# A change to a kernel

A Trainium2 kernel in raw Bass. Each change is traced through the code before it is run; then its result is given, and at the end why.

## The inputs

The reference program's inputs, by name, type and shape:

~~~text
L0_attn_x: float32 [8, 256, 256]
L0_attn_Wqkv: float32 [256, 768]
L0_attn_bqkv: float32 [768]
L0_attn_Wout: float32 [256, 256]
L0_attn_bout: float32 [256]
L0_attn_slopes: float32 [16]
L0_ffn_gate_w: float32 [64, 256]
L0_ffn_w_gate: float32 [64, 96, 256]
L0_ffn_w_up: float32 [64, 96, 256]
L0_ffn_w_down: float32 [64, 256, 96]
L1_attn_slope_rate: float32 [16, 1, 1]
L1_attn_w_qkv: float32 [6144, 256]
L1_attn_w_gate: float32 [2048, 256]
L1_attn_w_out: float32 [256, 2048]
L1_attn_norm_w: float32 [2048]
L1_ffn_w_gate: float32 [1024, 256]
L1_ffn_w_up: float32 [1024, 256]
L1_ffn_w_down: float32 [256, 1024]
~~~

## The kernel

This version passes the check below. Parts that the changes do not touch are left out, as marked.

~~~python
from contextlib import ExitStack
import numpy as np
import concourse.bass as bass
from concourse import mybir
F32 = mybir.dt.float32
F32R = mybir.dt.float32r
BF16 = mybir.dt.bfloat16
I32 = mybir.dt.int32
U32 = mybir.dt.uint32
ALU = mybir.AluOpType
ACT = mybir.ActivationFunctionType
AX = mybir.AxisListType.X
P = 128
NB, SEQ, D = 8, 256, 256
T = NB * SEQ
TB = SEQ // P
DC = D // P
H0, HD0 = 16, 16
G0 = 4
NG = H0 // G0
E, TOPK, FE = 64, 8, 96
CAP = 2 * T * TOPK // E
CT = CAP // P
H1, HD1 = 16, 128
C1 = H1 * HD1
FH = 1024
HJ = FH // P
EPS_LN, EPS_RMS = 1e-5, 1e-6
LOWEST = -3.0e38
VG = C1 // 512
HW, FW = DC * 3 * HD1, DC * 2 * P
OUT_SPLIT = H1 - 2
RING = 4
LAYER0_R_WORDS = 2 * DC * SEQ + 2 * DC * 3 * D
HQ = P // (2 * HD0)
ROW_FILLS = 2 * (CAP // 2) // (H1 * SEQ // D)
# ... lines 37 to 39 left out
EXPERT_WORDS = 2 * (DC * 2 * FE + D) + 4 * CT * D + 2 * CAP
EXPERT_R_WORDS = 4 * (DC * 2 * FE + D) + 4 * DC * CAP + 4 * CAP
W1_WORDS = DC * C1 * 4 + H1 * D + 3 * HJ * D
W1_PIECES = E // 2
DROPPED = 65536.0
SENDS = 4
COMBINE_FROM = E - TOPK + 3
CONSTS = {}
# ... lines 48 to 52 left out
NCONST = _at
def shape_constants():
    p = np.arange(P)[:, None]
    i = np.arange(SEQ)[None, :]
    c = np.zeros((P, NCONST), np.float32)
    def put(name, a):
        c[:, CONSTS[name][0]:CONSTS[name][1]] = a
# ... lines 60 to 67 left out
    def __init__(self, eng, sem, per, turn):
        self.eng, self.sem, self.per, self.base, self.n = eng, sem, per, turn * per, 0
    def done(self, ins):
        ins.then_inc(self.sem, 1)
        self.n += 1
    def settled(self, alone=None):
        self.eng.wait_ge(self.sem, self.base + self.n)
        if alone is not None:
            self.eng.sem_inc(alone, 1)
    def end(self):
        assert self.n == self.per, (self.n, self.per)
def build(nc, x, consts, ids, w0, b0qk, b0v, w0out, b0out, slopes0, gatew, moe_in, moe_down,
          slopes1, w1, norm1, identity, out,
          xhat_rows, slot_ids, y_rows):
    with ExitStack() as ctx:
        def sb(name, shape, dt=F32):
            return ctx.enter_context(nc.sbuf_tensor(name, shape, dt))
        def sem(name):
            return ctx.enter_context(nc.semaphore(name))
        bank = [ctx.enter_context(nc.psum_tensor(f"bank{i}", [P, 512], F32)) for i in range(8)]
        X = sb("X", [P, T // P, D])
# ... lines 89 to 91 left out
        nslope = sb("nslope", [P, H0 + H1])
        D1 = sb("D1", [P, H1, SEQ])
        W1 = sb("W1", [P, W1_WORDS])
        nrm = sb("nrm", [P, H1])
        SLOT = sb("SLOT", [P, NB, TB * TOPK], I32)
        WGT = sb("WGT", [P, NB, TB * TOPK])
# ... lines 98 to 128 left out
        def stage(*tensors):
            with ExitStack() as own:
                takes = [region(own.enter_context(nc.sbuf_tensor(name, [P, words], dt)))
                         for name, words, dt in tensors]
            return takes if len(takes) > 1 else takes[0]
# ... lines 134 to 136 left out
        WF = take([HJ, FW + D])
        def out_weights(h):
            return W1h[:, h + 2, HW:] if h < OUT_SPLIT else WF[:, h - OUT_SPLIT, FW:]
# ... lines 140 to 144 left out
        PX = [take_s([DC, HQ, 2, SEQ]) for _ in range(2)]
        PJ = [take([HQ, DC, 2, P]) for _ in range(2)]
        cst = take([NCONST])
        def const(name):
            a, b = CONSTS[name]
            return cst[:, a:b]
# ... lines 151 to 154 left out
        GW = take([DC, E])
# ... lines 156 to 184 left out
        WE = DC * 2 * FE
# ... lines 186 to 193 left out
        xh3 = take([TB, D])
        Whi1, Wlo1 = ([take_r([DC * 512], F32R) for _ in range(2)] for _ in range(2))
        x3hi, x3lo, x4hi, x4lo = (take_r([DC, SEQ], F32R) for _ in range(4))
        qkD = [take([2, SEQ]) for _ in range(2)]
        vD = take([TB, C1])
        PD = [take([3, P]) for _ in range(2)]
        sgF = [p.rearrange("p a b -> p (a b)")[:, 0:SEQ] for p in PD]
        gD = [take([SEQ]) for _ in range(2)]
        ghi, glo = ([take_r([SEQ], F32R) for _ in range(2)] for _ in range(2))
        sq = [take([SEQ]) for _ in range(2)]
        ssq = take([SEQ])
        x3 = take([TB, D])
        xh4 = xh3
        NAMES = """
        x_first x_loaded ident_loaded consts_loaded small_loaded w0_loaded w0o_loaded norm_loaded nslope_ready decay0_exp
        decay1_exp decay0_ready decay1_ready bf_ready cleared_v half_ready
        a_w0hi a_w0lo a_xlo a_bqz
        a_xhat a_xT_ps a_xT a_q_ps a_k_ps a_v_ps a_q a_k a_v a_sc_ps a_prob a_pv_ps a_oT
        a_out_ps a_x1 a_xh2 a_x2T_ps a_x2T a_log_ps a_logit a_ln_steps a_var a_rstd a_ln2_steps a_var2 a_rstd2
        a_sel_steps a_ntop a_exp a_selb a_rank_ps a_pos_steps a_slot_steps a_scat zeros_ready low_rows_cleared high_rows_cleared
        b_x_ps b_xhi b_xlo b_whi b_wlo b_dhi b_dlo
        b_gu_ps b_silu b_h b_hhi b_hlo b_y_ps b_ya b_yb
        l1_loaded w1o_scaled dve_carrier pool_carrier
        d_sidx d_wcur d_comb_steps d_ln3_steps d_var3 d_rstd3 d_xh3 d_x3T_ps d_x3T d_x3lo d_x4lo d_whi d_wlo d_v_ps d_v
        d_qk_ps d_qk d_g_ps d_g d_s_ps d_p d_o_ps d_go d_sq d_ssq d_y_ps d_ssq_ps d_var d_rms d_x3
        d_ln4_steps d_var4 d_rstd4 d_xh4 d_x4T_ps d_x4T d_h_ps d_sg d_h d_hhi d_hlo d_down d_ghi d_glo d_out d_stored
        """.split()
        S = {n: sem(n) for n in NAMES}
        b_wgu = [sem(f"b_wgu{i}") for i in range(2)]
        b_wdn = [sem(f"b_wdn{i}") for i in range(2)]
        b_rows = [sem(f"b_rows{i}") for i in range(2)]
        b_stored = [sem(f"b_stored{i}") for i in range(2)]
        a_sent = [sem(f"a_sent{i}") for i in range(SENDS)]
        d_row = [sem(f"d_row{i}") for i in range(TB * TOPK)]
        def row_at(t, k):
            return t * RING + k % RING
        def column(t, k):
            return t * TOPK + TOPK - 1 - k
        V_USE, F_USE, H_USE, USES = 0, VG, VG + HJ, VG + HJ + H1
        def use_number(turn, i):
            if isinstance(turn, int) and turn == 0:
                return i if i < F_USE else i - HJ
            n = turn * USES + (i - HJ)
            return n - VG if isinstance(turn, int) and turn == NB else n
        def uses(front, back):
            return [i for i in range(USES) if (back if F_USE <= i < H_USE else
                                               front or (back and H_USE <= i < H_USE + 2))]
        def two_ahead(turn, i, front, back):
            now = uses(front, back)
            last = isinstance(turn, int) and turn >= LASTB
            line = now + ([] if not front else uses(False, True)[:2] if last else uses(True, True)[:2])
            k = now.index(i) + 2
            if k >= len(line):
                return None
            return (turn if k < len(now) else turn + 1), line[k]
        def raw_weights(i):
            if i < F_USE:
                return W1v[:, i, :]
            if i < H_USE:
                return WF[:, i - F_USE, :] if i >= F_USE + 2 else WF[:, i - F_USE, 0:FW]
            return W1h[:, i - H_USE, :]
        def after(eng, name, value):
            if not isinstance(value, int) or value > 0:
                eng.wait_ge(S[name], value)
        NSMALL = 5
        STATS = ((0, 1), (1, 2), (2, NB))
        B2 = 2
        LASTB = NB - 1
        SENT = 16 * TB * TOPK
        def all_sent(eng):
            for i in range(SENDS):
                eng.wait_ge(a_sent[i], SENT * (NB // SENDS))
        block = ctx.enter_context(nc.Block())
        @block.sync
        def _(sp):
            sp.dma_start(X[:, 0:TB, :], x[:, 0:TB, :]).then_inc(S["x_first"], 16)
            sp.dma_start(ident[:], identity).then_inc(S["ident_loaded"], 16)
            sp.dma_start(cst, consts).then_inc(S["consts_loaded"], 16)
            sp.dma_start(W0, w0).then_inc(S["w0_loaded"], 16)
            sp.dma_start(W0o, w0out).then_inc(S["w0o_loaded"], 16)
            sp.dma_start(GW, gatew).then_inc(S["w0o_loaded"], 16)
            sp.dma_start(nrm[:], norm1).then_inc(S["norm_loaded"], 16)
            sp.wait_ge(S["zeros_ready"], 1)
            n = H1 * SEQ // D
            pieces = y_rows.rearrange("(e h j n) d -> h j e (n d)", h=2, j=ROW_FILLS // 2, n=n)
            for h, done in enumerate(("low_rows_cleared", "high_rows_cleared")):
                for j in range(ROW_FILLS // 2):
                    zeros = D1[E * (j % 2):E * (j % 2 + 1)].rearrange("p a b -> p (a b)")
                    sp.dma_start(pieces[h, j], zeros).then_inc(S[done], 16)
            sp.wait_ge(S["a_pv_ps"], NB * DC)
            def load_expert(e, s):
                after(sp, "b_wlo", e - 1)
                after(sp, "b_dlo", e - 1)
                sp.dma_start(Wraw[s][:, 0:WE], moe_in[bass.ds(e, 1)].rearrange("a p n -> (a p) n")
                             ).then_inc(b_wgu[s], 16)
                sp.dma_start(Wraw[s][0:FE, WE:], moe_down[bass.ds(e, 1)].rearrange("a f d -> (a f) d")
                             ).then_inc(b_wdn[s], 16)
            def store_expert(e, s):
                sp.wait_ge(S["b_ya"], e + 1)
                sp.wait_ge(S["b_yb"], e + 1)
                sp.dma_start(y_rows[bass.ds(e * CAP, CAP), :].rearrange("(p c) d -> p c d", c=CT),
                             yo[s]).then_inc(b_stored[s], 16)
            def expert_step(e, s, more=True):
                if more:
                    load_expert(e + 2, s)
                store_expert(e - 1, 1 - s)
            for s in range(2):
                load_expert(s, s)
            all_sent(sp)
            load_expert(2, 0)
            def load_layer1(i):
                n = W1_WORDS // W1_PIECES
                sp.dma_start(W1[:, bass.ds(i * n, n)], w1[:, bass.ds(i * n, n)]).then_inc(S["l1_loaded"], 16)
            with sp.Fori(0, E // B2 - 2) as i:
                expert_step(i * 2 + 1, 1)
                load_layer1(i)
                expert_step(i * 2 + 2, 0)
            expert_step(E - 3, 1)
            load_layer1(E // B2 - 2)
            expert_step(E - 2, 0, more=False)
            load_layer1(E // B2 - 1)
            expert_step(E - 1, 1, more=False)
            store_expert(E - 1, 1)
            for s in range(2):
                sp.wait_ge(b_stored[s], 16 * E // 2)
            with sp.Fori(0, NB) as b:
                sp.wait_ge(S["d_out"], b + 1)
                sp.dma_start(out[bass.ds(b * SEQ, SEQ), :].rearrange("(t p) d -> p t d", p=P),
                             x3).then_inc(S["d_stored"], 16)
            sp.wait_ge(S["d_stored"], 16 * NB)
        def a_scatter(pool, b, pairs=range(TB * TOPK)):
            if pairs[0] == 0:
                pool.wait_ge(S["a_scat"], b + 1)
                pool.sem_inc(S["pool_carrier"], 1)
            for c in pairs:
                pool.indirect_dma_start(
                    y_rows, bass.IndirectOffsetOnAxis(ap=scat[b % SENDS][:, c:c + 1].bitcast(U32), axis=0),
                    xh2[b % SENDS][:, c // TOPK, :], None, bounds_check=E * CAP - 1, oob_is_err=False,
                ).then_inc(a_sent[b % SENDS], 16)
        def rsqrt(pool, ready, done, v, r, n):
            pool.wait_ge(S[ready], n)
            pool.tensor_tensor(r, v, half[:, 0:v.shape[-1]], ALU.pow).then_inc(S[done], 1)
        @block.gpsimd
        def _(pool):
            pool.memset(one[:], 1.0)
            pool.memset(half[:], -0.5).then_inc(S["half_ready"], 1)
            pool.memset(D1[:], 0.0).then_inc(S["zeros_ready"], 1)
            pool.wait_ge(S["half_ready"], 1)
            for i, (lo, hi) in enumerate(STATS):
                rsqrt(pool, "a_var", "a_rstd", varA[:, lo * TB:hi * TB], rstdA[:, lo * TB:hi * TB], i + 1)
            def turn(b, back, send):
                if send:
                    if b == 2:
                        pool.wait_ge(S["low_rows_cleared"], 16 * (ROW_FILLS // 2))
                    if b == 3:
                        pool.wait_ge(S["high_rows_cleared"], 16 * (ROW_FILLS // 2))
                    a_scatter(pool, b - 2, range(5))
                if back:
                    rsqrt(pool, "a_var2", "a_rstd2", var2[:], rstd2[:], b)
                if send:
                    a_scatter(pool, b - 2, range(5, TB * TOPK))
            for b in range(NB + 1):
                turn(b, b > 0, b > 1)
            a_scatter(pool, LASTB)
            pool.wait_ge(S["a_slot_steps"], NB * SLOT_STEPS)
            all_sent(pool)
            def load_rows(e, s):
                if not isinstance(e, int) or e >= B2:
                    pool.wait_ge(S["b_x_ps"], e - 1)
                    pool.wait_ge(b_rows[s], (e - s) * 8)
                    pool.sem_inc(S["pool_carrier"], 1)
                pool.dma_start(xg[s], y_rows[bass.ds(e * CAP, CAP), :].rearrange("(p c) d -> p c d", c=CT)
                               ).then_inc(b_rows[s], 16)
            for e in range(B2):
                load_rows(e, e)
            with pool.Fori(1, E // B2) as i:
                for s in range(B2):
                    load_rows(i * B2 + s, s)
            def slots_of(b):
                pool.tensor_copy(sidx[:], SLOT[:, b, :] if isinstance(b, int) else
                                 SLOT[:, bass.ds(b, 1), :].rearrange("p a n -> p (a n)")
                                 ).then_inc(S["d_sidx"], 1)
                pool.wait_ge(S["d_sidx"], b + 1)
                pool.sem_inc(S["pool_carrier"], 1)
            def gather_rows(b, k):
                if k >= RING:
                    pool.wait_ge(S["d_comb_steps"], b * COMB_STEPS + TB * (k - RING + 1))
                    pool.sem_inc(S["pool_carrier"], 1)
                for t in range(TB):
                    gather_row(column(t, k), row_at(t, k))
            def gather_row(c, at):
                pool.indirect_dma_start(
                    rows[:, at, :], None, y_rows,
                    bass.IndirectOffsetOnAxis(ap=sidx[:, c:c + 1].bitcast(U32), axis=0),
                    bounds_check=E * CAP - 1, oob_is_err=False).then_inc(d_row[c], 16)
            slots_of(0)
            for k in range(TOPK):
                top_expert = E - TOPK + k
                pool.wait_ge(b_stored[0], 16 * (top_expert // 2 + 1))
                pool.wait_ge(b_stored[1], 16 * ((top_expert + 1) // 2))
                gather_rows(0, k)
            rsqrt(pool, "d_var3", "d_rstd3", var[:], rstd[:], 1)
            def dturn(b, ahead, back):
                if back:
                    rsqrt(pool, "d_var", "d_rms", var2[:], rstd2[:], b)
                    rsqrt(pool, "d_var4", "d_rstd4", var2[:], rstd2[:], b)
                if ahead:
                    pool.wait_ge(S["d_comb_steps"], (b + 1) * COMB_STEPS)
                    slots_of(b + 1)
                for h in range(H1):
                    if ahead and h < TOPK:
                        gather_rows(b + 1, h)
                    if ahead and h == 11:
                        rsqrt(pool, "d_var3", "d_rstd3", var[:], rstd[:], b + 2)
                    if h > 0:
                        pool.wait_ge(S["d_sq"], b * H1 + h + 1)
                        if h > 1:
                            pool.wait_ge(S["d_ssq"], b * (H1 - 1) + h - 1)
                        pool.tensor_tensor(ssq, ssq, sq[h % 2], ALU.add).then_inc(S["d_ssq"], 1)
            dturn(0, True, False)
            with pool.Fori(1, LASTB) as b:
                dturn(b, True, True)
            dturn(LASTB, False, True)
            rsqrt(pool, "d_var", "d_rms", var2[:], rstd2[:], NB)
            rsqrt(pool, "d_var4", "d_rstd4", var2[:], rstd2[:], NB)
        @block.tensor
        def _(pe):
            def transpose4(dst, src):
                for c in range(DC):
                    for t in range(TB):
                        ins = pe.transpose(dst[:, c * SEQ + t * P:c * SEQ + (t + 1) * P],
                                           src[:, t, c * P:(c + 1) * P], ident[:])
                return ins
            def keep_warm(scratch, n):
                for _ in range(n):
                    pe.matmul(scratch[:, 0:P], ident[:], ident[:], start=True, stop=True)
            def a_trans(b):
                pe.wait_ge(S["a_xhat"], b + 1)
                after(pe, "a_pos_steps", (b - 2) * POS_STEPS)
                transpose4(bank[0], xhA).then_inc(S["a_xT_ps"], 1)
            def a_query(b):
                pe.wait_ge(S["a_xlo"], b + 1)
                after(pe, "a_x1", b - 1)
                a_feature_major(0, 2).then_inc(S["a_q_ps"], 1)
            def a_key(b):
                after(pe, "a_k", b)
                a_feature_major(1, 1).then_inc(S["a_k_ps"], 1)
            def a_feature_major(which, bk):
                pe.wait_ge(S["a_w0lo"], which + 1)
                for m in range(DC):
                    cols = slice(which * D + m * P, which * D + (m + 1) * P)
                    for k, (c, W, x_) in enumerate((c, W, x_) for c in range(DC) for W, x_ in (
                            (W0hi, xAhi), (W0hi, xAlo), (W0lo, xAhi))):
                        ins = pe.matmul(bank[bk][:, m * SEQ:(m + 1) * SEQ], W[:, c, cols], x_[:, c, :],
                                        start=(k == 0), stop=(k == 3 * DC - 1))
                return ins
            def a_value(b):
                pe.wait_ge(S["a_q"], b + 1)
                pe.wait_ge(S["a_w0lo"], 3)
                for t in range(TB):
                    o = bank[2][:, t * D:(t + 1) * D]
                    for k, (c, x_, W) in enumerate((c, x_, W) for c in range(DC) for x_, W in (
                            (xAhi, W0hi), (xAhi, W0lo), (xAlo, W0hi))):
                        pe.matmul(o, x_[:, c, t * P:(t + 1) * P], W[:, c, 2 * D:3 * D], start=(k == 0), stop=False)
                    ins = pe.matmul(o, ident[:], bv, start=False, stop=True)
                ins.then_inc(S["a_v_ps"], 1)
            def a_out(b):
                pe.wait_ge(S["a_oT"], b + 1)
                pe.wait_ge(S["a_v"], min(b + 2, NB))
                if b == 0:
                    pe.wait_ge(S["w0o_loaded"], 32)
                    pe.wait_ge(S["x_loaded"], 16)
                for t in range(TB):
                    o = bank[2][:, t * D:(t + 1) * D]
                    for c in range(DC):
                        pe.matmul(o, oTA[:, c, t * P:(t + 1) * P], W0o[:, c, :], start=(c == 0), stop=False)
                    pe.matmul(o, ident[:], bo, start=False, stop=False)
                    ins = pe.matmul(o, ident[:], X[:, b * TB + t, :], start=False, stop=True)
                ins.then_inc(S["a_out_ps"], 1)
            def a_scores(b, n):
                if n == 0:
                    pe.wait_ge(S["a_q"], b + 1)
                    pe.wait_ge(S["a_k"], b + 1)
                q, k_ = qz[b % 2], kf[b % 2]
                for g in range(HQ):
                    r = slice(32 * g, 32 * g + 32)
                    after(pe, "a_prob", (3 * b + n - 1) * HQ + g + 1)
                    if n == 1:
                        for m in range(DC):
                            ins = pe.matmul(bank[3 + g][:, m * 2 * P:(m + 1) * 2 * P], k_[r, m, P:SEQ],
                                            q[r, m, :, P:SEQ], start=True, stop=True)
                    else:
                        m = n // 2
                        ins = pe.matmul(bank[3 + g][:, :], k_[r, m, 0:P], q[r, m, :, :], start=True, stop=True)
                    ins.then_inc(S["a_sc_ps"], 1)
            def a_attend(b, m):
                if m == 0:
                    after(pe, "a_oT", b)
                    pe.wait_ge(S["a_v"], b + 1)
                pe.wait_ge(S["a_prob"], (3 * b + (2 if m == 0 else 3)) * HQ)
                for odd in range(2):
                    for t in range(TB):
                        last = odd == 1 and t == TB - 1
                        for g in range(HQ):
                            h = 8 * m + 2 * g + odd
                            rhs = PX[b % 2][:, m, g, odd, :] if t == 0 else PJ[b % 2][:, g, m, odd, :]
                            ins = pe.matmul(bank[7][32 * g:32 * g + 32, m * SEQ + t * P:(m + 1) * SEQ],
                                            vz[b % 2][:, t, h, :], rhs, start=(odd == 0 and t == 0), stop=last,
                                            skip_group_check=True)
                ins.then_inc(S["a_pv_ps"], 1)
            def a_back2(b):
                pe.wait_ge(S["a_xh2"], b + 1)
                pe.wait_ge(S["a_xlo"], min(b + 3, NB))
                transpose4(bank[0], xh2[b % SENDS]).then_inc(S["a_x2T_ps"], 1)
            def a_logits(b):
                pe.wait_ge(S["a_x2T"], b + 1)
                for t in range(TB):
                    for c in range(DC):
                        ins = pe.matmul(bank[0][:, t * E:(t + 1) * E], x2T[:, c, t * P:(t + 1) * P],
                                        GW[:, c, :], start=(c == 0), stop=(c == DC - 1))
                ins.then_inc(S["a_log_ps"], 1)
            def a_rank(b):
                pe.wait_ge(S["a_selb"], 2 * b + 2)
                for t in range(TB):
                    o = bank[0][:, t * E:(t + 1) * E]
                    pe.matmul(o, before_b[:], sel_b[:, t, :], start=True, stop=False)
                    ins = pe.matmul(o, ones_b[:], seen_b[:, t, :], start=False, stop=True)
                ins.then_inc(S["a_rank_ps"], 1)
            def turn(b, front, ahead, back):
                if ahead:
                    a_trans(b + 1)
                if front:
                    a_scores(b, 0)
                if back:
                    a_out(b - 1)
                if ahead:
                    a_query(b + 1)
                if front:
                    a_scores(b, 1)
                if ahead:
                    a_key(b + 1)
                if front:
                    a_attend(b, 0)
                    a_scores(b, 2)
                if ahead:
                    a_value(b + 1)
                if back:
                    a_back2(b - 1)
                    a_logits(b - 1)
                if front:
                    a_attend(b, 1)
                if back:
                    a_rank(b - 1)
            pe.wait_ge(S["ident_loaded"], 16)
            a_trans(0)
            a_query(0)
            a_key(0)
            pe.wait_ge(S["small_loaded"], 16 * NSMALL)
            a_value(0)
            pe.wait_ge(S["bf_ready"], 2)
            pe.wait_ge(S["cleared_v"], 1)
            for b in range(NB + 1):
                turn(b, b < NB, b + 1 < NB, b > 0)
            pe.wait_ge(S["a_pos_steps"], NB * POS_STEPS)
            def b_trans(e, s):
                pe.wait_ge(b_rows[s], (e - s) * 8 + 16)
                after(pe, "b_xlo", 2 * e)
                for c in range(DC):
                    for t in range(CT):
                        ins = pe.transpose(bank[c][:, t * P:(t + 1) * P], xg[s][:, t, c * P:(c + 1) * P], ident[:])
                ins.then_inc(S["b_x_ps"], 1)
            def b_hidden(e, s):
                pe.wait_ge(S["b_wlo"], e + 1)
                pe.wait_ge(S["b_xlo"], 2 * e + 2)
                after(pe, "b_h", e - 1)
                for w in range(2):
                    n = 0
                    for c in range(DC):
                        at = (c * 2 + w) * FE
                        for W, x_ in ((Whi, xhi), (Whi, xlo), (Wlo, xhi)):
                            ins = pe.matmul(bank[2 + 2 * s + w][0:FE, :], W[s][:, at:at + FE], x_[s][:, c, :],
                                            start=(n == 0), stop=(n == 3 * DC - 1))
                            n += 1
                    ins.then_inc(S["b_gu_ps"], 1)
            def b_out(e, s):
                pe.wait_ge(S["b_hlo"], e + 1)
                pe.wait_ge(S["b_dlo"], e + 1)
                for n in range(2):
                    after(pe, "b_ya" if n == 0 else "b_yb", e)
                    for t in range(2):
                        q = 2 * n + t
                        for k, (h, W) in enumerate(((hhi, Whi), (hhi, Wlo), (hlo, Whi))):
                            ins = pe.matmul(bank[6 + n][:, t * D:(t + 1) * D], h[s][0:FE, q * P:(q + 1) * P],
                                            W[s][0:FE, WE:], start=(k == 0), stop=(k == 2))
                    ins.then_inc(S["b_y_ps"], 1)
            def b_pair(i):
                for s in (1, 0):
                    e = i * 2 + (1 if s else 2)
                    b_trans(e + 1, 1 - s)
                    b_hidden(e, s)
                    b_out(e - 1, 1 - s)
            all_sent(pe)
            keep_warm(bank[6], 22)
            b_trans(0, 0)
            b_trans(1, 1)
            b_hidden(0, 0)
            b_pair(0)
            with pe.Fori(1, E // B2 - 1) as i:
                b_pair(i)
            b_hidden(E - 1, 1)
            b_out(E - 2, 0)
            b_out(E - 1, 1)
            pe.wait_ge(S["b_ya"], E)
            pe.wait_ge(S["b_yb"], E)
            pe.wait_ge(S["l1_loaded"], 16 * W1_PIECES)
            def d_trans3(b):
                pe.wait_ge(S["d_xh3"], b + 1)
                after(pe, "d_x4lo", b - 1)
                after(pe, "d_out", b - 1)
                transpose4(bank[0], xh3).then_inc(S["d_x3T_ps"], 1)
            def d_values(b, tiles):
                for n in tiles:
                    t, g = n % 2, n // 2
                    if n == 0:
                        pe.wait_ge(S["d_x3lo"], b + 1)
                        after(pe, "d_qk", b * H1 - 1)
                    elif n == 1:
                        after(pe, "d_qk", b * H1)
                    elif n == 2:
                        after(pe, "d_p", b * H1)
                    elif n == 4:
                        after(pe, "d_go", b * H1)
                        after(pe, "d_sq", b * H1)
                    elif n >= 6:
                        pe.wait_ge(S["d_v"], b * 8 + n - 5)
                    s = g % 2
                    pe.wait_ge(S["d_whi"], use_number(b, V_USE + g) + 1)
                    for k, (x_, W, c) in enumerate((x_, W, c) for x_, W in (
                            (x3hi, Whi1), (x3lo, Whi1), (x3hi, Wlo1)) for c in range(DC)):
                        if k == 2 * DC:
# ... lines 634 to 637 left out
            def three_passes(outs, use, s, step, hi, lo):
                pe.wait_ge(S["d_whi"], use + 1)
                for n, (out, at) in enumerate(outs):
                    for c in range(DC):
                        for x_ in (hi, lo):
# ... lines 643 to 661 left out
            def d_scores(b, h):
                pe.wait_ge(S["d_qk"], b * H1 + h + 1)
                after(pe, "d_p", b * H1 + h - 1)
                qk = qkD[h % 2]
                pe.matmul(bank[3 + h % 2][:, 0:SEQ], qk[:, 1, 0:P], qk[:, 0, :], start=True, stop=True)
                pe.matmul(bank[3 + h % 2][:, SEQ:SEQ + P], qk[:, 1, P:SEQ], qk[:, 0, P:SEQ],
                          start=True, stop=True).then_inc(S["d_s_ps"], 1)
            def d_attend(b, h):
                pe.wait_ge(S["d_p"], b * H1 + h + 1)
                pe.wait_ge(S["d_g"], b * H1 + h + 1)
                Ph = PD[h % 2]
                o = bank[5 + h % 2]
                vh = slice(h * HD1, (h + 1) * HD1)
                pe.matmul(o[:, SEQ:2 * SEQ], vD[:, 0, vh], Ph[:, 0:2, :], start=True, stop=False)
                pe.matmul(o[:, SEQ + P:2 * SEQ], vD[:, 1, vh], Ph[:, 2, :], start=False,
                          stop=True).then_inc(S["d_o_ps"], 1)
            def d_project_out(b, h):
# ... lines 679 to 688 left out
                for t in range(TB):
                    for k, (g, W) in enumerate(terms):
                        ins = pe.matmul(bank[7][:, t * D:(t + 1) * D], g[h % 2][:, t * P:(t + 1) * P],
                                        W[h % 2][:, HW:] if W else out_weights(h),
# ... lines 693 to 695 left out
            def d_square_sums(b):
                pe.wait_ge(S["d_ssq"], (b + 1) * (H1 - 1))
                after(pe, "d_x3lo", b + 2 if not isinstance(b, int) or b < LASTB else NB)
                for t in range(TB):
                    ins = pe.matmul(bank[0][:, t:t + 1], ssq[:, t * P:(t + 1) * P], one[:],
                                    start=True, stop=True)
                ins.then_inc(S["d_ssq_ps"], 1)
            def d_trans4(b):
                pe.wait_ge(S["d_xh4"], b + 1)
                pe.wait_ge(S["d_var"], b + 1)
                transpose4(bank[0], xh4).then_inc(S["d_x4T_ps"], 1)
# ... lines 707 to 718 left out
            def d_down(b, j):
                pe.wait_ge(S["d_hlo"], b * HJ + j + 1)
                pe.wait_ge(S["d_wlo"], use_number(b + 1, F_USE + j + 2) + 1)
                at = FW if j < HJ - 2 else HW
                for t in range(TB):
                    for k, (g, W) in enumerate(((ghi, Whi1), (ghi, Wlo1), (glo, Whi1))):
                        ins = pe.matmul(bank[0][:, t * D:(t + 1) * D], g[j % 2][:, t * P:(t + 1) * P],
                                        W[j % 2][:, at:at + D], start=(j == 0 and t == 0 and k == 0),
                                        stop=(j == HJ - 1), skip_group_check=True)
                ins.then_inc(S["d_down"], 1)
# ... lines 729 to 772 left out
            keep_warm(bank[7], 6)
            d_values(0, range(2))
            dturn(0, True, False)
            dturn(1, True, True)
            with pe.Fori(2, LASTB) as b:
                dturn(b, True, True)
            dturn(LASTB, True, True)
            dturn(NB, False, True)
        @block.scalar
        def _(act):
            act.dma_start(slope[:, 0:H0], slopes0.partition_broadcast(P)).then_inc(S["small_loaded"], 16)
            act.dma_start(slope[:, H0:], slopes1.partition_broadcast(P)).then_inc(S["small_loaded"], 16)
            act.dma_start(bqk, b0qk).then_inc(S["small_loaded"], 16)
            act.dma_start(bv, b0v.partition_broadcast(P)).then_inc(S["small_loaded"], 16)
            act.dma_start(bo, b0out.partition_broadcast(P)).then_inc(S["small_loaded"], 16)
            act.dma_start(X[:, TB:, :], x[:, TB:, :]).then_inc(S["x_loaded"], 16)
            def decay(l, dst, done, heads):
                for h in heads:
                    n = l * H0 + h
                    ins = nc.scalar.activation(dst[:, h, :], dist, ACT.Exp, scale=nslope[:, n:n + 1])
                    if h % 4 == 3:
                        ins.then_inc(S[done], 1)
            act.wait_ge(S["w0_loaded"], 16)
            for i in range(3):
                cols = slice(i * D, (i + 1) * D)
                nc.scalar.activation(W0hi[:, :, cols], W0[:, :, cols], ACT.Copy).then_inc(S["a_w0hi"], 1)
            def copy(dst, src, ready, n, done):
                act.wait_ge(S[ready], n)
                nc.scalar.activation(dst, src, ACT.Copy).then_inc(S[done], 1)
            def split(a, n=DC):
                return a.rearrange("p (a b) -> p a b", a=n)
            def a_xT(b):
                after(act, "a_v_ps", b)
                copy(xAhi, split(bank[0][:, :]), "a_xT_ps", b + 1, "a_xT")
            def a_x1(b):
                copy(X[:, b * TB:(b + 1) * TB, :], split(bank[2][:, :]), "a_out_ps", b + 1, "a_x1")
            def a_query(b):
                act.wait_ge(S["a_q_ps"], b + 1)
                after(act, "a_sc_ps", (b - 1) * 3 * HQ)
                for m in range(DC):
                    for odd in range(2):
                        ins = nc.scalar.activation(qz[b % 2][:, m, odd, :], bank[2][:, m * SEQ:(m + 1) * SEQ],
                                                   ACT.Identity, bias=bqz[:, m, odd:odd + 1],
                                                   scale=parity[:, odd:odd + 1])
                ins.then_inc(S["a_q"], 1)
            def a_keys(b):
                act.wait_ge(S["a_k_ps"], b + 1)
                after(act, "a_sc_ps", (b - 1) * 3 * HQ)
                for m in range(DC):
                    ins = nc.scalar.activation(kf[b % 2][:, m, :], bank[1][:, m * SEQ:(m + 1) * SEQ], ACT.Identity,
                                               bias=bqk[:, 2 + m:3 + m])
                ins.then_inc(S["a_k"], 1)
            def a_vals(b):
                act.wait_ge(S["a_v_ps"], b + 1)
                after(act, "a_pv_ps", (b - 1) * DC)
                for t in range(TB):
                    dst = vz[b % 2][:, t, :, :].rearrange("p a b -> p (a b)")
                    dst = bass.AP(dst.tensor, dst.offset, [dst.ap[0], [4 * HD0, H0 // 2], [3 * HD0, 2], [1, HD0]])
                    ins = nc.scalar.activation(dst, bank[2][:, t * D:(t + 1) * D].rearrange(
                        "p (a b c) -> p a b c", b=2, c=HD0), ACT.Copy)
                ins.then_inc(S["a_v"], 1)
            def a_oT(b):
                after(act, "a_out_ps", b)
                copy(oTA, split(bank[7][:, :]), "a_pv_ps", (b + 1) * DC, "a_oT")
            def a_back2(b):
                after(act, "a_log_ps", b)
                copy(x2T, split(bank[0][:, :]), "a_x2T_ps", b + 1, "a_x2T")
            def a_exp(b):
                act.wait_ge(S["a_ntop"], b + 1)
                after(act, "a_slot_steps", b * SLOT_STEPS)
                for t in range(TB):
                    ins = nc.scalar.activation(prob[:, t, :], logit[:, t, :], ACT.Exp, bias=ntop[:, t:t + 1],
                                               accum_out=psumx[:, t:t + 1])
                ins.then_inc(S["a_exp"], 1)
            def turn(b, front, ahead, back):
                if ahead:
                    a_xT(b + 1)
                if back:
                    a_x1(b - 1)
                if ahead:
                    a_query(b + 1)
                    a_keys(b + 1)
                    a_vals(b + 1)
                if back:
                    a_back2(b - 1)
                    a_exp(b - 1)
                if front:
                    a_oT(b)
            a_xT(0)
            act.wait_ge(S["consts_loaded"], 16)
            act.wait_ge(S["nslope_ready"], 1)
            act.wait_ge(S["a_bqz"], 1)
            a_query(0)
            a_keys(0)
            decay(0, D0, "decay0_exp", range(H0 // 2))
            act.wait_ge(S["cleared_v"], 1)
            a_vals(0)
            decay(0, D0, "decay0_exp", range(H0 // 2, H0))
            for b in range(NB + 1):
                turn(b, b < NB, b + 1 < NB, b > 0)
            act.wait_ge(S["high_rows_cleared"], 16 * (ROW_FILLS // 2))
            decay(1, D1, "decay1_exp", range(H1))
            act.wait_ge(S["a_slot_steps"], NB * SLOT_STEPS)
            def b_copy(e, s):
                after(act, "b_gu_ps", 2 * e - 2)
                act.wait_ge(S["b_x_ps"], e + 1)
                for c in range(DC):
                    nc.scalar.activation(xhi[s][:, c, :], bank[c][:, :], ACT.Copy).then_inc(S["b_xhi"], 1)
            def b_gate_up(e, s):
                act.wait_ge(b_wgu[s], (e - s) * 8 + 16)
                after(act, "b_gu_ps", 2 * e - 2)
                nc.scalar.activation(Whi[s][:, 0:WE], Wraw[s][:, 0:WE], ACT.Copy).then_inc(S["b_whi"], 1)
            def b_down(e, s):
                act.wait_ge(b_wdn[s], (e - s) * 8 + 16)
                after(act, "b_y_ps", 2 * e - 2)
                nc.scalar.activation(Whi[s][0:FE, WE:], Wraw[s][0:FE, WE:], ACT.Copy).then_inc(S["b_dhi"], 1)
            def b_silu(e, s):
                after(act, "b_hlo", e - 1)
                act.wait_ge(S["b_gu_ps"], 2 * e + 1)
                nc.scalar.activation(hB[s][0:FE, :], bank[2 + 2 * s][0:FE, :], ACT.Silu).then_inc(S["b_silu"], 1)
            def b_hidden(e, s):
                after(act, "b_y_ps", 2 * e - 2)
                copy(hhi[s][0:FE, :], hB[s][0:FE, :], "b_h", e + 1, "b_hhi")
            def b_result(e, s):
                if not isinstance(e, int) or e >= 2:
                    act.wait_ge(b_stored[s], (e - s) * 8)
                copy(yo[s][:, 0:2, :], split(bank[6][:, :]), "b_y_ps", 2 * e + 1, "b_ya")
            def b_pair(i):
                for s in (1, 0):
                    e = i * 2 + (1 if s else 2)
                    b_copy(e + 1, 1 - s)
                    b_gate_up(e + 1, 1 - s)
                    b_silu(e, s)
                    b_hidden(e, s)
                    b_result(e - 1, 1 - s)
                    b_down(e + 1, 1 - s)
            for e in range(2):
                b_gate_up(e, e)
                b_down(e, e)
            for e in range(2):
                b_copy(e, e)
            b_silu(0, 0)
            b_hidden(0, 0)
            b_pair(0)
            with act.Fori(1, E // B2 - 1) as i:
                b_pair(i)
            b_silu(E - 1, 1)
            b_hidden(E - 1, 1)
            b_result(E - 2, 0)
            b_result(E - 1, 1)
            for s in range(2):
                act.wait_ge(b_stored[s], 16 * E // 2)
            act.wait_ge(S["b_yb"], E)
            def split_weights(turn, i):
                W = raw_weights(i)
                nc.scalar.activation(Whi1[i % 2][:, 0:W.shape[1]], W, ACT.Copy).then_inc(S["d_whi"], 1)
            def refill(turn, i, front, back):
                if two_ahead(turn, i, front, back):
                    split_weights(*two_ahead(turn, i, front, back))
            def d_high3(b):
                after(act, "d_g_ps", b * H1)
                copy(x3hi, split(bank[0][:, :]), "d_x3T_ps", b + 1, "d_x3T")
            def d_front(b, back, tiles):
                for n in tiles:
                    t, g = n % 2, n // 2
                    if back and n == 6:
                        d_high4(b - 1)
                    act.wait_ge(S["d_v_ps"], b * 8 + n + 1)
                    nc.scalar.activation(vD[:, t, g * 512:(g + 1) * 512], bank[1 + n % 6][:, :],
                                         ACT.Silu).then_inc(S["d_v"], 1)
                    if t == TB - 1:
                        refill(b, V_USE + g, True, back)
            def d_high4(b):
                after(act, "d_h_ps", b * HJ)
                copy(x4hi, split(bank[0][:, :]), "d_x4T_ps", b + 1, "d_x4T")
            def d_back(b, front):
                if not front:
                    d_high4(b)
                for j in range(HJ):
                    act.wait_ge(S["d_h_ps"], b * HJ + j + 1)
                    if j > 1:
                        act.wait_ge(S["d_hlo"], b * HJ + j - 1)
                    nc.scalar.activation(sgF[j % 2], bank[1 + j % 4][:, 0:SEQ], ACT.Silu).then_inc(S["d_sg"], 1)
# ... lines 956 to 961 left out
            def d_refill(b, h, back):
                act.wait_ge(S["d_g_ps"], b * H1 + h + 1)
                if h >= 2:
                    act.wait_ge(S["d_y_ps"], b * H1 + h - 1)
                elif back:
                    act.wait_ge(S["d_down"], b * HJ - 1 + h)
                refill(b, H_USE + h, True, back)
            def d_high_gated(b, h):
                if h == 0:
                    after(act, "d_down", b * HJ)
                copy(ghi[h % 2], gD[h % 2], "d_go", b * H1 + h + 1, "d_ghi")
# ... lines 973 to 1024 left out
        def _(dve):
# ... lines 1026 to 1028 left out
            def decay(dst, ready, done, groups):
                for g in groups:
                    hs = slice(4 * g, 4 * g + 4)
                    dve.wait_ge(S[ready], g + 1)
                    nc.vector.tensor_tensor(dst[:, hs, :], dst[:, hs, :],
                                            causal.unsqueeze(1).broadcast_to([P, 4, SEQ]),
                                            ALU.mult).then_inc(S[done], 1)
# ... lines 1036 to 1045 left out
            def scale_rows(src, dst, mv_, rstd_, turn, rstd_done, free, done):
                for name, n in free:
                    after(dve, name, n)
                dve.wait_ge(S[rstd_done], turn + 1)
                for t in range(TB):
                    ins = nc.vector.tensor_scalar(dst[:, t, :], src(t), mv_[:, t, 0:1], rstd_[:, t:t + 1],
                                                  ALU.subtract, ALU.mult)
                ins.then_inc(S[done], 1)
            def normalize(src, dst, bn_, mv_, var_, rstd_, steps_sem, per, turn, var_done, rstd_done, free, done):
                variances(src, bn_, mv_, var_, steps_sem, per, turn, var_done)
                scale_rows(src, dst, mv_, rstd_, turn, rstd_done, free, done)
            def xtile(b, t):
                return X[:, b * TB + t, :] if isinstance(b, int) else \
                    X[:, bass.ds(b * TB + t, 1), :].rearrange("p a d -> p (a d)")
# ... lines 1060 to 1071 left out
            def a_norm(b):
                after(dve, "a_xT_ps", b)
                dve.wait_ge(S["a_rstd"], min(b + 1, len(STATS)))
                for t in range(TB):
                    n = b * TB + t
                    ins = nc.vector.tensor_scalar(xhA[:, t, :], X[:, n, :], mvA[:, n, 0:1], rstdA[:, n:n + 1],
                                                  ALU.subtract, ALU.mult)
                ins.then_inc(S["a_xhat"], 1)
            def low_part(dst, src, hi):
                return nc.vector.tensor_tensor(dst, src, hi.bitcast(F32), ALU.subtract)
            def a_xlo(b):
                dve.wait_ge(S["a_xT"], b + 1)
                after(dve, "a_v_ps", b)
                low_part(xAlo, bank[0][:, :].rearrange("p (a b) -> p a b", a=DC), xAhi).then_inc(S["a_xlo"], 1)
# ... lines 1086 to 1104 left out
            def a_stats2(b):
                dve.wait_ge(S["a_x1"], b + 1)
                variances(lambda t: xtile(b, t), bn2, mv2, var2, "a_ln2_steps", 4, b, "a_var2")
            def a_norm2(b):
                if b >= SENDS:
                    dve.wait_ge(a_sent[b % SENDS], SENT * (b // SENDS))
                scale_rows(lambda t: xtile(b, t), xh2[b % SENDS], mv2, rstd2, b, "a_rstd2", (), "a_xh2")
# ... lines 1112 to 1169 left out
                def of_batch(tensor):
                    return tensor[:, b, :] if isinstance(b, int) else \
                        tensor[:, bass.ds(b, 1), :].rearrange("p a n -> p (a n)")
# ... lines 1173 to 1179 left out
            def a_slots3(b):
                dve.wait_ge(S["a_slot_steps"], (b + 1) * SLOT_STEPS)
                nc.vector.tensor_copy(scat[b % SENDS], wsum).then_inc(S["a_scat"], 1)
            def turn(b, front, ahead, back):
                if ahead:
                    a_xlo(b + 1)
                if front:
                    a_mask(b, 0)
                if back:
                    a_stats2(b - 1)
                if front:
                    a_mask(b, 1)
                if back:
                    a_norm2(b - 1)
                if front:
                    a_mask(b, 2)
                if b == 0:
                    a_stats(2)
                if b + 2 < NB:
                    a_norm(b + 2)
                if back:
                    a_select(b - 1)
                    a_places(b - 1)
                    a_slots1(b - 1)
                    a_slots2(b - 1)
                    a_slots3(b - 1)
# ... lines 1206 to 1214 left out
            nc.vector.tensor_copy(before_b[:], const("before")).then_inc(S["bf_ready"], 1)
# ... lines 1216 to 1226 left out
            for b in range(NB + 1):
                turn(b, b < NB, b + 1 < NB, b > 0)
            decay(D1, "decay1_exp", "decay1_ready", range(4))
            def b_copy(e, s):
                after(dve, "b_gu_ps", 2 * e - 2)
                for c in range(DC):
                    dve.wait_ge(S["b_xhi"], 2 * e + c + 1)
                    nc.vector.tensor_tensor(xlo[s][:, c, :], bank[c][:, :], xhi[s][:, c, :].bitcast(F32),
                                            ALU.subtract).then_inc(S["b_xlo"], 1)
            def b_gate_up(e, s):
                dve.wait_ge(S["b_whi"], e + 1)
                after(dve, "b_gu_ps", 2 * e - 2)
                nc.vector.tensor_tensor(Wlo[s][:, 0:WE], Wraw[s][:, 0:WE], Whi[s][:, 0:WE].bitcast(F32),
                                        ALU.subtract).then_inc(S["b_wlo"], 1)
            def b_down(e, s):
                dve.wait_ge(S["b_dhi"], e + 1)
                after(dve, "b_y_ps", 2 * e - 2)
                nc.vector.tensor_tensor(Wlo[s][0:FE, WE:], Wraw[s][0:FE, WE:], Whi[s][0:FE, WE:].bitcast(F32),
                                        ALU.subtract).then_inc(S["b_dlo"], 1)
            def b_mul(e, s):
                dve.wait_ge(S["b_silu"], e + 1)
                dve.wait_ge(S["b_gu_ps"], 2 * e + 2)
                nc.vector.tensor_tensor(hB[s][0:FE, :], hB[s][0:FE, :], bank[3 + 2 * s][0:FE, :],
                                        ALU.mult).then_inc(S["b_h"], 1)
            def b_rest(e, s):
                dve.wait_ge(S["b_hhi"], e + 1)
                after(dve, "b_y_ps", 2 * e - 2)
                nc.vector.tensor_tensor(hlo[s][0:FE, :], hB[s][0:FE, :], hhi[s][0:FE, :].bitcast(F32),
                                        ALU.subtract).then_inc(S["b_hlo"], 1)
            def b_result(e, s):
                if not isinstance(e, int) or e >= 2:
                    dve.wait_ge(b_stored[s], (e - s) * 8)
                dve.wait_ge(S["b_y_ps"], 2 * e + 2)
                nc.vector.tensor_copy(yo[s][:, 2:4, :], bank[7][:, :].rearrange("p (a b) -> p a b", a=2)
                                      ).then_inc(S["b_yb"], 1)
# ... lines 1262 to 1271 left out
            def d_weights(b):
                after(dve, "d_comb_steps", b * COMB_STEPS)
                nc.vector.tensor_scalar(wcur[:], WGT[:, b, :] if isinstance(b, int) else
                                        WGT[:, bass.ds(b, 1), :].rearrange("p a n -> p (a n)"),
                                        1.0, None, ALU.mult).then_inc(S["d_wcur"], 1)
                dve.wait_ge(S["d_wcur"], b + 1)
# ... lines 1278 to 1311 left out
            def split_weights(turn, i):
                W = raw_weights(i)
                dve.wait_ge(S["d_whi"], use_number(turn, i) + 1)
                low_part(Wlo1[i % 2][:, 0:W.shape[1]], W, Whi1[i % 2][:, 0:W.shape[1]]).then_inc(S["d_wlo"], 1)
            def refill(turn, i, front, back):
                if two_ahead(turn, i, front, back):
                    split_weights(*two_ahead(turn, i, front, back))
            def d_low3(b):
                after(dve, "d_g_ps", b * H1)
                dve.wait_ge(S["d_x3T"], b + 1)
                low_part(x3lo, bank[0][:, :].rearrange("p (a b) -> p a b", a=DC), x3hi).then_inc(S["d_x3lo"], 1)
            def d_low4(b):
                after(dve, "d_h_ps", b * HJ)
                dve.wait_ge(S["d_x4T"], b + 1)
                low_part(x4lo, bank[0][:, :].rearrange("p (a b) -> p a b", a=DC), x4hi).then_inc(S["d_x4lo"], 1)
# ... lines 1327 to 1329 left out
            def d_norm3(b):
                dve.wait_ge(S["d_comb_steps"], (b + 1) * COMB_STEPS)
                dve.sem_inc(S["dve_carrier"], 1)
                normalize(lambda t: xtile(b, t), xh3, bn, mv, var, rstd, "d_ln3_steps", 4, b, "d_var3",
                          "d_rstd3", (("d_x4T_ps", b - 1), ("d_x3T_ps", b)), "d_xh3")
            def d_mask(b, h):
                dve.wait_ge(S["d_s_ps"], b * H1 + h + 1)
                after(dve, "d_o_ps", b * H1 + h - 1)
                s = bank[3 + h % 2]
                nc.vector.tensor_tensor(PD[h % 2][:, 0:2, :].rearrange("p a b -> p (a b)"), s[:, 0:SEQ],
                                        D1[:, h, :], ALU.mult)
                nc.vector.tensor_tensor(PD[h % 2][:, 2, :], s[:, SEQ:SEQ + P], D1[:, h, 0:P],
                                        ALU.mult).then_inc(S["d_p"], 1)
            def d_gate(b, h):
                dve.wait_ge(S["d_sq"], b * H1 + h + 1)
                nc.vector.scalar_tensor_tensor(out=gD[h % 2], in0=gD[h % 2], scalar=1.0,
                                               in1=bank[5 + h % 2][:, SEQ:2 * SEQ], op0=ALU.add,
                                               op1=ALU.mult).then_inc(S["d_go"], 1)
            def d_mean_square(b):
                dve.wait_ge(S["d_ssq_ps"], b + 1)
                nc.vector.tensor_scalar(var2[:], bank[0][:, 0:TB], 1.0 / C1, EPS_RMS, ALU.mult,
                                        ALU.add).then_inc(S["d_var"], 1)
# ... lines 1352 to 1362 left out
            def d_ffn(b, front):
                for j in range(HJ):
                    dve.wait_ge(S["d_sg"], b * HJ + j + 1)
                    nc.vector.tensor_tensor(sgF[j % 2], sgF[j % 2], bank[1 + j % 4][:, SEQ:2 * SEQ],
                                            ALU.mult).then_inc(S["d_h"], 1)
                    refill(b + 1, F_USE + j, front, True)
                    dve.wait_ge(S["d_hhi"], b * HJ + j + 1)
                    low_part(glo[j % 2], sgF[j % 2], ghi[j % 2]).then_inc(S["d_hlo"], 1)
            def d_result(b):
                dve.wait_ge(S["d_down"], (b + 1) * HJ)
                nc.vector.tensor_tensor(x3, bank[0][:, :].rearrange("p (a b) -> p a b", a=TB), x3,
                                        ALU.add).then_inc(S["d_out"], 1)
            def dturn(b, ahead, front, back):
                if back:
                    d_mean_square(b - 1)
# ... lines 1378 to 1392 left out
                if front:
                    for h in range(H1):
# ... lines 1395 to 1399 left out
                        if back and h == 0:
                            d_result(b - 1)
                        if ahead and h == 1:
                            d_weights(b + 1)
                        if ahead and 2 <= h < 2 + TOPK:
                            d_combine(b + 1, h - 2)
                        if ahead and h == 11:
                            d_norm3(b + 1)
                        if ahead and h == H1 - 2:
                            d_low3(b + 1)
                        d_gate(b, h)
# ... lines 1411 to 1425 left out
POS_STEPS = 5
SEL_STEPS = 5
COMB_STEPS = TB * TOPK
def _chunks(a):
    return np.ascontiguousarray(a.reshape(-1, P, a.shape[1]).transpose(1, 0, 2))
def kernel(**inputs):
# ... lines 1432 to 1468 left out
    for name, v in ins.items():
        v = np.ascontiguousarray(v)
        arrays[f"in_{name}"] = v
        args.append(nc.dram_tensor(f"in_{name}", v.shape, mybir.dt.from_np(v.dtype), kind="ExternalInput").ap())
    args.append(nc.dram_tensor("out_0", (T, D), F32, kind="ExternalOutput").ap())
    args.append(nc.dram_tensor("xhat_rows", (T, D), F32, kind="Internal").ap())
    args.append(nc.dram_tensor("slot_ids", (E * CAP, 1), I32, kind="Internal").ap())
    args.append(nc.dram_tensor("y_rows", (E * CAP, D), F32, kind="Internal").ap())
# ... lines 1477 to 1480 left out
~~~

## The check

Each version is built for the chip and then run in the instruction-level simulator with its race detector on. The run must end, and the outputs must be finite and agree with the reference within bounds. A version can fail by a data race, a semaphore race, a deadlock, NaN or inf, wrong values, a read of memory that it has not written, or a refusal by the build. The simulator fills memory that was never written with NaN and refuses most reads of bytes that still belong to an earlier tile.

## Change 1, to the kernel above

~~~diff
--- before.py
+++ after.py
@@ -273,13 +273,6 @@
             sp.dma_start(W0o, w0out).then_inc(S["w0o_loaded"], 16)
             sp.dma_start(GW, gatew).then_inc(S["w0o_loaded"], 16)
             sp.dma_start(nrm[:], norm1).then_inc(S["norm_loaded"], 16)
-            sp.wait_ge(S["zeros_ready"], 1)
-            n = H1 * SEQ // D
-            pieces = y_rows.rearrange("(e h j n) d -> h j e (n d)", h=2, j=ROW_FILLS // 2, n=n)
-            for h, done in enumerate(("low_rows_cleared", "high_rows_cleared")):
-                for j in range(ROW_FILLS // 2):
-                    zeros = D1[E * (j % 2):E * (j % 2 + 1)].rearrange("p a b -> p (a b)")
-                    sp.dma_start(pieces[h, j], zeros).then_inc(S[done], 16)
             sp.wait_ge(S["a_pv_ps"], NB * DC)
             def load_expert(e, s):
                 after(sp, "b_wlo", e - 1)
@@ -343,10 +336,6 @@
                 rsqrt(pool, "a_var", "a_rstd", varA[:, lo * TB:hi * TB], rstdA[:, lo * TB:hi * TB], i + 1)
             def turn(b, back, send):
                 if send:
-                    if b == 2:
-                        pool.wait_ge(S["low_rows_cleared"], 16 * (ROW_FILLS // 2))
-                    if b == 3:
-                        pool.wait_ge(S["high_rows_cleared"], 16 * (ROW_FILLS // 2))
                     a_scatter(pool, b - 2, range(5))
                 if back:
                     rsqrt(pool, "a_var2", "a_rstd2", var2[:], rstd2[:], b)
@@ -870,7 +859,6 @@
             decay(0, D0, "decay0_exp", range(H0 // 2, H0))
             for b in range(NB + 1):
                 turn(b, b < NB, b + 1 < NB, b > 0)
-            act.wait_ge(S["high_rows_cleared"], 16 * (ROW_FILLS // 2))
             decay(1, D1, "decay1_exp", range(H1))
             act.wait_ge(S["a_slot_steps"], NB * SLOT_STEPS)
             def b_copy(e, s):
~~~

### Trace

1. The diff, hunk by hunk.
   - Sync queue: removes the wait on `zeros_ready`, the `pieces` view, and the `ROW_FILLS` DMAs that write zeros from D1 into `y_rows` and raise `low_rows_cleared` and `high_rows_cleared`.
   - Pool `turn`: removes the waits on those two semaphores at b == 2 and b == 3.
   - Scalar: removes the wait on `high_rows_cleared` before `decay(1, D1, ...)`.

2. Semaphore ends. `low_rows_cleared` had one printed waiter (Pool, b == 2); `high_rows_cleared` had two (Pool b == 3, Scalar). All go, and all incrementers go. The names stay in `NAMES` without use. `zeros_ready` is still incremented by `pool.memset(D1[:], 0.0).then_inc(S["zeros_ready"], 1)`, and its printed waiter is gone. No printed wait is left unmet, so no hang comes from here.

3. What did the fills write? `n = H1*SEQ//D` = 16*256/256 = 16 rows. T = 2048, CAP = 2*2048*8/64 = 512, so `y_rows` has 64*512 = 32768 rows of 256. ROW_FILLS = 2*256/16 = 32; each fill covers E = 64 experts times 16 rows, 1024 rows. 32*1024 = 32768: every row. The removed code initialised all of `y_rows`, an "Internal" DRAM tensor.

4. Who else writes `y_rows` before its first read? `a_scatter` sends `TB * TOPK` = 16 columns of 128 rows for each of 8 batches: 16*128*8 = 16384 rows, fewer if some are dropped through `bounds_check`. Capacity is 32768 rows. At least 16384 rows therefore receive no write in phase A. `store_expert` writes rows only after the expert's result, so it cannot come before the expert's load.

5. Who reads them? `pool.dma_start(xg[s], y_rows[bass.ds(e * CAP, CAP), :]...)` loads all 512 rows of each expert with no count limiting it. Over 64 experts it reads every row once, before `store_expert(e)`. Could expert 0 by chance be full? In total half the slots are empty at best, so some expert has unfilled rows whatever the routing is. The reads do meet unwritten DRAM.

6. Does NaN from these rows spread? The simulator fills unwritten memory with NaN. `b_trans` passes each `xg` tile through `pe.transpose(..., ident[:])`, after `pe.wait_ge(b_rows[s], ...)`. The Trainium skill describes a transpose as a MATMUL with transpose mode on and identity as one operand. Whether NaN crosses between rows there or not, the NaN row itself arrives in PSUM `bank[c]`. `b_copy` then copies to `xhi`, and DVE subtracts to `xlo`; both carry NaN in the token columns. `b_hidden` multiplies with the token as moving column, so gate and up are NaN there; `b_silu`, `b_mul`, `b_rest` keep it; `b_out` produces NaN rows in `yo`, which are stored to `y_rows`.

7. Could the output be clean all the same? `gather_rows` reads by slot, only rows that were assigned. Row isolation would hold if the arithmetic is per token. A NaN then stays in unassigned slots and never reaches `out`. The check, however, names NaN "on the way" and reads of memory never written. Does anything printed mask the rows, as a predicate or a count? No: the load, the transposes and both matmuls use full extents.

8. The race side. D1 now has the Pool memset and later Scalar's `decay(1, D1, ...)` writes. Scalar formerly waited for `high_rows_cleared`, which followed `zeros_ready`. Is an order left? Scalar's `turn` for the batches waits on `a_var2`-linked events: `a_back2` waits `a_x2T_ps`, which needs `a_xh2`, which needs `a_rstd2` from Pool's rsqrt, issued after the memset and after `pool.wait_ge(S["half_ready"], 1)`. Pool queue order alone does not tie cores; yet `a_exp` depends on those later Pool instructions, far later. The Trainium skill says that each Q7 core serves partitions 16k..16k+15 of every instruction in turn, and an instruction completes only when all eight cores are done, so a later Pool completion implies each core has finished its share of the memset. That orders it.

9. Scatter against scatter: slots are distinct rows by rank; the fills were the only other writers in phase A. Loads follow `all_sent(pool)`. Nothing new is unordered.

10. Weighing. The earliest certain event is Pool's row load bringing unwritten rows of `y_rows` into `xg`, whose full tiles TensorE transposes. It can be reported as a read of unwritten memory or as NaN. A DMA from DRAM copies the fill, and the first engine to compute on it produces non-finite values. The data holds NaN rather than bytes of an earlier tile, so the forecast is failure as NaN on the way, with a refused uninitialised read as the alternative label.

Verdict before the run: it produces NaN or inf (chance of passing: 4 in 100).

### Result

The version produced NaN or inf.

~~~text
NonfiniteError: y_rows has 89088 nan elements, 67.96875%
~~~

## Why change 1 failed

Another version passed the same check. Against the failing version (the hunks that bear on the fault; 2 others are left out):

~~~diff
--- before.py
+++ after.py
@@ -273,6 +273,13 @@
             sp.dma_start(W0o, w0out).then_inc(S["w0o_loaded"], 16)
             sp.dma_start(GW, gatew).then_inc(S["w0o_loaded"], 16)
             sp.dma_start(nrm[:], norm1).then_inc(S["norm_loaded"], 16)
+            sp.wait_ge(S["zeros_ready"], 1)
+            n = H1 * SEQ // D
+            pieces = y_rows.rearrange("(e h j n) d -> h j e (n d)", h=2, j=ROW_FILLS // 2, n=n)
+            for h, done in enumerate(("low_rows_cleared", "high_rows_cleared")):
+                for j in range(ROW_FILLS // 2):
+                    zeros = D1[E * (j % 2):E * (j % 2 + 1)].rearrange("p a b -> p (a b)")
+                    sp.dma_start(pieces[h, j], zeros).then_inc(S[done], 16)
             sp.wait_ge(S["a_pv_ps"], NB * DC)
             def load_expert(e, s):
                 after(sp, "b_wlo", e - 1)
@@ -336,6 +343,10 @@
                 rsqrt(pool, "a_var", "a_rstd", varA[:, lo * TB:hi * TB], rstdA[:, lo * TB:hi * TB], i + 1)
             def turn(b, back, send):
                 if send:
+                    if b == 2:
+                        pool.wait_ge(S["low_rows_cleared"], 16 * (ROW_FILLS // 2))
+                    if b == 3:
+                        pool.wait_ge(S["high_rows_cleared"], 16 * (ROW_FILLS // 2))
                     a_scatter(pool, b - 2, range(5))
                 if back:
                     rsqrt(pool, "a_var2", "a_rstd2", var2[:], rstd2[:], b)
@@ -859,6 +871,7 @@
             decay(0, D0, "decay0_exp", range(H0 // 2, H0))
             for b in range(NB + 1):
                 turn(b, b < NB, b + 1 < NB, b > 0)
+            act.wait_ge(S["high_rows_cleared"], 16 * (ROW_FILLS // 2))
             decay(1, D1, "decay1_exp", range(H1))
             act.wait_ge(S["a_slot_steps"], NB * SLOT_STEPS)
             def b_copy(e, s):
~~~

The message fits the first expert loads. 89088 / 0.6796875 = 131072 elements, which is `CAP * D` = 512 * 256, one expert's block of `y_rows`. 89088 / 256 = 348 rows are NaN and 164 hold data.

With the fills gone, only `a_scatter` writes these rows before `load_rows`, and it sends at most 8 * 16 * 128 = 16384 of 32768 rows. `pool.dma_start(xg[s], y_rows[bass.ds(e * CAP, CAP), :]...)` reads all 512 rows with no count. The instruction is not named: the load is likely, as it precedes any `store_expert`, and expert 0 is likely since it loads first. The checker's NaN fill of unwritten memory gives the report.

The repair restores the `pieces` DMAs, which write zeros to all 32768 rows; the two Pool waits, so that a late zero cannot overwrite a scattered row; and Scalar's wait, so that `decay(1, D1, ...)` does not overwrite the zeros' source early. This cures the fault.

On a chip the rows would hold whatever the DRAM held. Per-token arithmetic would confine it to slots that are not gathered; `pe.transpose` is described by the Trainium skill as `in.T @ identity`. Whether NaN or inf leftovers spread in an fp32 transpose is not stated, so harm is unclear (not run).

The deciding rule comes from the stated check and the code.

The trace in hindsight. The forecast was right. Steps 3 to 5 decided it: 32 fills of 1024 rows covered 32768 rows, the scatters reach at most 16384, and the loads read everything. The result adds that 348 of one block's 512 rows were empty.

Step 10 is false in "the first engine to compute on it produces non-finite values": the message names `y_rows` itself, at one load's size, so the likely report is at the DMA read, before TensorE. The spread studied in steps 6 and 7 was not needed. Step 7 also misquotes the check: the words "on the way" do not stand in it; it lists NaN or inf, and a read of memory that the version has not written, as failures.

Step 9's "slots are distinct rows by rank" rests on left-out lines of `a_places` and `a_slots1`. The other counts hold. The result reports no race on D1, whose order step 8 argued.

To carry over. When a change removes a fill of a DRAM buffer, count the rows that remaining writers reach before the first read and compare them with the rows that read covers, even if the unused rows' results are never gathered.
